# A change to a kernel

A Trainium2 kernel in raw Bass. Each change is traced through the code before it is run; then its result is given, and at the end why.

## The inputs

From the reference program:

~~~python
kernel_name = 'mk_perceiver_d2_seqx_r8_a295b5'
~~~

The reference program's inputs, by name, type and shape:

~~~text
x: float32 [16, 64, 512]
ctx_4096: float32 [16, 1601, 512]
L0_xattn_Wq: float32 [512, 512]
L0_xattn_Wk: float32 [512, 128]
L0_xattn_Wv: float32 [512, 128]
L0_xattn_Wo: float32 [512, 512]
L0_attn_A_log: float32 [512, 16]
L0_attn_D: float32 [512]
L0_attn_x_proj_w: float32 [48, 512]
L0_attn_dt_proj_w: float32 [512, 16]
L0_attn_dt_proj_b: float32 [512]
L0_ffn_w_gate: float32 [256, 512]
L0_ffn_s_wgate: float32 [256]
L0_ffn_w_up: float32 [256, 512]
L0_ffn_s_wup: float32 [256]
L0_ffn_w_down: float32 [512, 256]
L0_ffn_s_wdown: float32 [512]
L0_ffn_inv_gate: float32 [512]
L0_ffn_inv_up: float32 [512]
L0_ffn_inv_inter: float32 [256]
L1_xattn_Wq: float32 [1536, 512]
L1_xattn_Wk: float32 [384, 512]
L1_xattn_Wv: float32 [384, 512]
L1_xattn_Wo: float32 [512, 1536]
L1_attn_W_in: float32 [2048, 512]
L1_attn_conv_w: float32 [1024, 4]
L1_attn_conv_b: float32 [1024]
L1_attn_Wx: float32 [64, 1024]
L1_attn_dt_ln_w: float32 [32]
L1_attn_b_ln_w: float32 [16]
L1_attn_c_ln_w: float32 [16]
L1_attn_Wdt: float32 [1024, 32]
L1_attn_dt_bias: float32 [1024]
L1_attn_A: float32 [1024, 16]
L1_attn_D_param: float32 [1024]
L1_attn_W_out: float32 [512, 1024]
L1_ffn_W_base: float32 [512, 512]
L1_ffn_b_base: float32 [512]
L1_ffn_W_gate: float32 [8, 512]
L1_ffn_W_thr: float32 [512]
L1_ffn_b_thr: float32 [1]
L1_ffn_A_w: float32 [8, 16, 512]
L1_ffn_B_w: float32 [8, 512, 16]
~~~

## The kernel

This version passes the check below. Parts that the changes do not touch are left out, as marked.

~~~python
from contextlib import ExitStack
import concourse.bass as bass
from concourse import mybir
F32 = mybir.dt.float32
BF16 = mybir.dt.bfloat16
F32R = mybir.dt.float32r
ALU = mybir.AluOpType
ACT = mybir.ActivationFunctionType
AX_X = mybir.AxisListType.X
P = 128
B, S, D = 16, 64, 512
CTX = 1601
NPAIR = B // 2
DC = D // P
EPS = 1e-5
KT = (CTX + P - 1) // P
# ... lines 17 to 21 left out
    def sb(self, name, shape, dt=F32):
        return self.ctx.enter_context(self.nc.sbuf_tensor(f"{self.tag}_{name}", shape, dt))
    def ps(self, name, shape, dt=F32):
        return self.ctx.enter_context(self.nc.psum_tensor(f"{self.tag}_{name}", shape, dt))
# ... lines 26 to 48 left out
TOK = B * S
# ... lines 50 to 100 left out
class TileNorm:
    def __init__(self, nc, r, consts, X, XnT, bank, xn=None):
        self.nc, self.consts, self.X, self.XnT, self.bank = nc, consts, X, XnT, bank
        self.xn = r.sb("n_xn", [P, 2, D]) if xn is None else xn
# ... lines 105 to 115 left out
    def statistics_of(self, dve, tiles):
# ... lines 117 to 120 left out
        for k, t in enumerate(tiles):
# ... lines 122 to 152 left out
N_STATE = 16
HALF = TOK // 2
NR = 4
class Rows:
    def __init__(self, r, bc_scratch, total):
        self.B = r.sb("Bn", [P, NR, HALF])
        self.C = r.sb("Cn", [P, NR, HALF])
        self.scratch, self.total = bc_scratch, total
        self.b_in = [r.sem(f"b_in{n}") for n in range(NR)]
        self.c_in = [r.sem(f"c_in{n}") for n in range(NR)]
    def load_b(self, sp, q):
        sp.dma_start(self.B[:, q % NR, :], self.row(q, 0)).then_inc(self.b_in[q % NR], 16)
    def load_c(self, sp, q):
        sp.dma_start(self.C[:, q % NR, :], self.row(q, N_STATE)).then_inc(self.c_in[q % NR], 16)
# ... lines 167 to 188 stand in the diff
        hcp = r.sb("hcp", [P, NP, HALF])
        cleared, da_ready, dbx_ready = r.sem("cleared"), r.sem("da_ready"), r.sem("dbx_ready")
        scaled_ready, db_full = r.sem("scaled_ready"), r.sem("db_full")
        h_ready, hc_ready, summed = r.sem("h_ready"), r.sem("hc_ready"), r.sem("summed")
        hcp_ready = r.sem("hcp_ready")
        y_ready, gated = r.sem("y_ready"), r.sem("gated")
        STEPS = [(half, n, c) for half in range(2) for n in range(N_STATE) for c in range(CN)]
        LAST = {s: (half, c) for s, (half, n, c) in enumerate(STEPS) if n == N_STATE - 1}
        numbers = range(len(STEPS))
        on_dve = [s for s in numbers if not c_on_pool(*STEPS[s])]
        on_pool = [s for s in numbers if c_on_pool(*STEPS[s])]
        b_on_pe = [s for s in numbers if STEPS[s][2] in B_ON_PE]
        b_on_pool = [s for s in numbers if STEPS[s][2] not in B_ON_PE]
        nth_dve = {s: k for k, s in enumerate(on_dve)}
        nth_pool = {s: k for k, s in enumerate(on_pool)}
# ... lines 204 to 220 stand in the diff
            return sum(1 for s in steps if s < CN * k)
        def tokens(tile, c, half):
            return tile[:, c, bass.ts(half, HALF)]
        def ring_q(half, n):
            return q0 + N_STATE * half + n
        with nc.Block() as block:
            @block.sync
            def _(sp):
                for k in range(2 * N_STATE):
                    q = q0 + k + NR
                    if q < rows.total:
                        sp.wait_ge(dbx_ready, (CN - len(B_ON_PE)) * (k + 1))
                        rows.load_b(sp, q)
                        sp.wait_ge(hc_ready, of_first(on_dve, k + 1))
                        sp.wait_ge(hcp_ready, of_first(on_pool, k + 1))
                        rows.load_c(sp, q)
            @block.scalar
            def _(act):
                def times_b(m, i):
                    if m >= 3 and i == 0:
                        act.wait_ge(db_full, NB * (m - 2))
                    t = TILES * (m // N_STATE) + i
                    nc.scalar.activation(scaled[:, m % 3, i, :], duT[:, t, :], ACT.Copy,
# ... lines 244 to 260 stand in the diff
            def _(pool):
                def gated_output(s):
                    half, c = LAST[s]
                    pool.wait_ge(y_ready, nth_finish[s] + 1)
                    nc.gpsimd.tensor_tensor(tokens(out, c, half), tokens(out, c, half), tokens(gate, c, half),
                                            ALU.mult).then_inc(gated, 1)
                def times_b(s):
                    half, n, c = STEPS[s]
                    q, k = ring_q(half, n), nth_b[s]
                    if k >= NS:
                        pool.wait_ge(h_ready, b_on_pool[k - NS] + 1)
                    pool.wait_ge(rows.b_in[q % NR], 16 * (q // NR + 1))
                    nc.gpsimd.tensor_tensor(dBx[:, k % NS, :], tokens(du, c, half), rows.B[:, q % NR, :],
                                            ALU.mult).then_inc(dbx_ready, 1)
                def times_c(s):
                    half, n, c = STEPS[s]
                    q, k = ring_q(half, n), nth_pool[s]
                    pool.wait_ge(h_ready, s + 1)
                    if k >= NP:
                        pool.wait_ge(summed, nth_sum[on_pool[k - NP]] + 1)
# ... lines 281 to 307 stand in the diff
                    if s in nth_dve:
                        if nth_dve[s]:
                            dve.wait_ge(hc_ready, nth_dve[s])
                        to = h[:, :]
                    else:
                        k = nth_pool[s]
                        if k >= NP:
                            dve.wait_ge(hcp_ready, k - NP + 1)
                        to = h_sb[:, k % NP, :]
                    nc.vector.tensor_tensor_scan(to, decay(s), entering, 0.0,
                                                 ALU.mult, ALU.add).then_inc(h_ready, 1)
                def times_c(s):
                    half, n, c = STEPS[s]
                    q, k = ring_q(half, n), nth_dve[s]
                    dve.wait_ge(h_ready, s + 1)
                    if k >= NH:
                        dve.wait_ge(summed, nth_sum[on_dve[k - NH]] + 1)
                    dve.wait_ge(rows.c_in[q % NR], 16 * (q // NR + 1))
                    nc.vector.tensor_tensor(hc[:, k % NH, :], h[:, :], rows.C[:, q % NR, :],
                                            ALU.mult).then_inc(hc_ready, 1)
                def finish(s):
# ... lines 329 to 332 left out
                    if gate is not None and half:
                        dve.wait_ge(y_ready, nth_finish[s] + 1)
                        nc.vector.tensor_tensor(tokens(out, c, half), tokens(out, c, half), tokens(gate, c, half),
                                                ALU.mult).then_inc(gated, 1)
                for s in range(0, len(STEPS), 2):
                    scan(s)
                    scan(s + 1)
                    for e in (s, s + 1):
                        if e in nth_dve:
                            times_c(e)
                    for f in finishes:
                        if finished_at(f) in (s, s + 1):
                            finish(f)
                for f in finishes:
                    if finished_at(f) >= len(STEPS):
                        finish(f)
            @block.tensor
            def _(pe):
# ... lines 351 to 363 stand in the diff
                    if s in nth_dve:
                        pe.wait_ge(hc_ready, nth_dve[s] + 1)
                        product = hc[:, nth_dve[s] % NH, :]
                    else:
                        pe.wait_ge(hcp_ready, nth_pool[s] + 1)
                        product = hcp[:, nth_pool[s] % NP, :]
                    if half and n == 0:
# ... lines 371 to 379 stand in the diff
        r.restart()
def project_out(nc, consts, tag, X, XnT, o_scratch, rec_scratch, Wo, heads, hd):
    G = 4
    QT = 256
    with ExitStack() as stack:
        r = Region(nc, stack, tag)
        wo = r.sb("wo", [P, G, D])
        oT = r.sb("oT", [P, G, TOK])
        on = r.sb("on", [P, G, TOK])
        rec = r.sb("rec", [heads, G, TOK])
        sel = r.sb("sel", [heads, heads, hd])
        ps = r.ps("ps", [P, 4, 512])
# ... lines 392 to 395 left out
        o_in = [r.sem(f"o_in{n}") for n in range(TOK // QT)]
        spread, normed, full, added = r.sem("spread"), r.sem("normed"), r.sem("full"), r.sem("added")
        half_rows = heads * hd // 2
        with nc.Block() as block:
            @block.sync
            def _(sp):
                sp.dma_start(rec[:, :, :], rec_scratch).then_inc(rec_in, 16)
                for n in range(TOK // QT):
# ... lines 404 to 472 left out
def l0_attention(nc, consts, X, x_rows, ctx_in, Wq, Wk, Wv, k_scratch, q_scratch, o_scratch, den_scratch):
    H, G, HD = 8, 4, 16
    HQ = G * S
    HG = 4
    NPH = H // 2
    MROW = 2 * HD
    ROWS = 3 * HD + 2
    TILES = [(0, 4), (4, 3), (7, 3), (10, 3)]
    CH = [(P * k0, min(P * n, CTX - P * k0)) for k0, n in TILES]
# ... lines 482 to 486 left out
    STEPS = 2 * KT
# ... lines 488 to 506 left out
    with ExitStack() as stack:
# ... lines 508 to 541 left out
        def queries(sp, b):
            for o in range(2):
                for part, row in ((0, 0), (0, HD), (1, MROW + 2)):
                    at = slice(64 * o + row, 64 * o + row + HD)
                    sp.dma_start(Qst[b % 2][at, :, :].bitcast(F32), q_rows[part, o, :, b]
# ... lines 547 to 556 left out
        def step_body(first):
# ... lines 558 to 593 left out
            def split_context(pool, link, m):
# ... lines 595 to 600 left out
                hi, lo = (part[:, :, k0:k0 + w] for part in ctx_p)
                link(nc.gpsimd.tensor_copy(hi, land[:, c % 2, :, 0:w]))
                nc.gpsimd.tensor_tensor(lo, land[:, c % 2, :, 0:w], hi.bitcast(F32), ALU.subtract).then_inc(lo_ready, 1)
            def split_k(pool, link, b, c):
# ... lines 605 to 608 left out
                hi, lo = (Khl[:, c % 2, part, 0:w] for part in range(2))
                link(nc.gpsimd.tensor_copy(hi, Kf[:, c % 2, 0:w]))
                nc.gpsimd.tensor_tensor(lo, Kf[:, c % 2, 0:w], hi.bitcast(F32), ALU.subtract).then_inc(k_split, 1)
            def drain(act, key):
# ... lines 613 to 622 left out
                else:
                    t0, nt = TILES[c]
# ... lines 625 to 627 left out
            def read_maxima(dve, link, b, g, between=None):
# ... lines 629 to 637 left out
                part = [mpz[:, :, MROW + n:P:64] for n in range(2)]
                link(nc.vector.tensor_copy(part[0], nm[:, :, :]))
                nc.vector.tensor_tensor(part[1], nm[:, :, :], part[0].bitcast(F32), ALU.subtract).then_inc(mp_ready, 1)
# ... lines 641 to 673 left out
            def project(pe, key, passes):
# ... lines 675 to 678 left out
                if kind == "T":
                    for t in range(TILES[c4][1]):
# ... lines 681 to 704 left out
            def first_batch():
                with nc.Block() as block:
                    @block.sync
                    def _(sp):
# ... lines 709 to 714 left out
                        parts = [part[:, :, :, :].rearrange("p b g t -> p b (g t)").bitcast(F32) for part in (Qhi, Qlo)]
                        for b, units in ((slice(0, 1), G), (slice(1, B), 2 * G)):
                            for part, ready in ((0, hi_out), (1, lo_out)):
                                sp.wait_ge(ready, units)
                                sp.dma_start(q_scratch[part, :, b], parts[part][:, b]
# ... lines 720 to 743 left out
                    def _(act):
                        def high_queries(n):
                            half, g = divmod(n, G)
                            act.wait_ge(q_full, n + 1)
                            nc.scalar.activation(Qhi[:, B // 2 * half:B // 2 * half + B // 2, g, :],
                                                 psQ[:, n % 3, :].rearrange("p (b t) -> p b t", t=S), ACT.Copy
# ... lines 750 to 770 left out
                    def _(dve):
# ... lines 772 to 787 left out
                        for n in range(2 * G):
# ... lines 789 to 791 left out
                            nc.vector.tensor_tensor(Qlo[:, at, g, :], psQ[:, n % 3, :].rearrange("p (b t) -> p b t", t=S),
# ... lines 793 to 837 left out
            def all_batches():
                N = STEPS * B
                with nc.Block() as block:
                    @block.sync
                    def _(sp):
                        def save(s):
                            sp.wait_ge(o_copied, s + 1)
                            sp.dma_start(o_scratch[s % 2, :, :, bass.ts(s // 2, S)],
                                         OT[:, s % 2, :].rearrange("p (g t) -> p g t", t=S)).then_inc(o_out[s % 2], 16)
                            if s:
                                save_reciprocals(s - 1)
                        def save_reciprocals(s):
                            sp.wait_ge(inverted, s + 1)
                            sp.dma_start(den_scratch[HG * (s % 2):HG * (s % 2) + HG, :, bass.ts(s // 2, S)],
                                         RT[HD:P:32, s % 2, :].rearrange("p (g t) -> p g t", t=S)
# ... lines 853 to 855 left out
                        for j in range(B):
                            if j > 0:
                                sp.wait_ge(e_full, STEPS * j)
# ... lines 859 to 887 left out
                    def _(act):
# ... lines 889 to 894 left out
                        for n in range(N):
                            s, k = divmod(n, KT)
                            if k:
                                done, passes = projection(s // 2, s % 2, k - 1)
                                if done and (passes is None or passes[-1] == len(PASSES) - 1):
# ... lines 900 to 905 left out
                            nc.scalar.activation(probs[0:KW[k], n % NPR, :, :].rearrange("p h q -> p (h q)"),
                                                 psE[0:KW[k], :], ACT.Exp, scale=HD ** -0.5).then_inc(e_free, 1)
# ... lines 908 to 922 left out
                    def _(pe):
# ... lines 924 to 938 left out
                        def weigh(n):
# ... lines 940 to 944 left out
                            for c, (t0, nt) in enumerate(TILES):
# ... lines 946 to 974 left out
        with ExitStack() as inner:
            q = Region(nc, inner, "A0")
            XnT = q.sb("XnT", [P, DC, TOK])
# ... lines 978 to 996 left out
            for part in ctx_p + Kst:
                nc.gpsimd.memset(part[:, :, CTX:CTXP].bitcast(F32), 0.0)
            nc.gpsimd.memset(mpz[:, :, :].bitcast(F32), 0.0).then_inc(made, 1)
            Qhi = q.sb("Qhi", [P, B, G, S], F32R)
            Qlo = q.sb("Qlo", [P, B, G, S], F32R)
# ... lines 1002 to 1019 left out
def l0_mamba(nc, consts, X, A_log, Dw, xproj, dtw, dtb, bc_scratch, ffn_weights, project):
    R, CN = 16, D // P
    RN = R + 2 * N_STATE
    with ExitStack() as stack:
        r = Region(nc, stack, "B")
        XnT = r.sb("XnT", [P, DC, TOK])
        wx = r.sb("wx", [P, DC, RN])
        wdt = r.sb("wdt", [R, D])
        A = r.sb("A", [P, CN, N_STATE])
        Dd = r.sb("Dd", [P, CN])
        bias = r.sb("bias", [P, CN])
        xpT = r.sb("xpT", [RN, TOK])
        delta = r.sb("delta", [P, CN, TOK])
        du = r.sb("du", [P, CN, TOK])
        duT = r.sb("duT", [P, NPAIR, len(B_ON_PE) * P])
# ... lines 1035 to 1038 left out
        z_made, delta_made, du_made, b_out = r.sem("z_made"), r.sem("delta_made"), r.sem("du_made"), r.sem("b_out")
        ORDER = B_ON_PE + tuple(c for c in range(CN) if c not in B_ON_PE)
        t_full = r.sem("t_full")
        b_full, duT_full, duT_out = r.sem("b_full"), r.sem("duT_full"), r.sem("duT_out")
        for dst, src in ((wx[:, :, :], xproj), (wdt[:, :], dtw), (A[:, :, :], A_log), (Dd[:, :], Dw),
                         (bias[:, :], dtb)):
            nc.sync.dma_start(dst, src).then_inc(loaded, 16)
        project(XnT)
        ffn_weights.load()
# ... lines 1048 to 1053 stand in the diff
            with nc.Block() as block:
                @block.sync
                def _(sp):
                    sp.wait_ge(x_out, 2)
                    sp.dma_start(bc_scratch[:, :], xpT[R:RN, :]).then_inc(out_done, 16)
                    sp.wait_ge(out_done, 16)
                    for k in range(NR):
                        rows.load_b(sp, k)
                        rows.load_c(sp, k)
                @block.tensor
                def _(pe):
# ... lines 1065 to 1071 left out
                    for k, c in enumerate(ORDER):
                        if k == CN - 1:
# ... lines 1074 to 1078 left out
                        if k == 0:
                            for t in range(NPAIR):
                                last = nc.tensor.transpose(ps[:, 2 * ORDER[-1], RN * t:RN * t + RN],
                                                           xpT[:, bass.ts(t, P)], consts["ident"][0:RN, 0:RN])
                            last.then_inc(b_full, 1)
                    for k, c in enumerate(B_ON_PE):
                        pe.wait_ge(du_made, k + 1)
                        for t in range(NPAIR):
                            last = nc.tensor.transpose(ps[:, 2 * c + t // 4, bass.ts(t % 4, P)],
                                                       du[:, c, bass.ts(t, P)], consts["ident"][:, :])
                        last.then_inc(duT_full, 1)
                @block.vector
                def _(dve):
# ... lines 1092 to 1094 left out
                    for k, c in enumerate(ORDER):
                        dve.wait_ge(abs_made, k + 1)
                        nc.vector.tensor_scalar(delta[:, c, :], z_of(c), bias[:, c:c + 1], 0.0, ALU.add, ALU.max
                                                ).then_inc(z_made, 1)
                        if k == 0:
                            dve.wait_ge(b_full, 1)
                            nc.vector.tensor_copy(Bt[:, :, :], ps[:, 2 * ORDER[-1], 0:NPAIR * RN].rearrange(
                                "p (t n) -> p t n", n=RN)).then_inc(b_out, 1)
                    for k, c in enumerate(ORDER):
                        dve.wait_ge(z_made, k + 1)
# ... lines 1105 to 1118 stand in the diff
                @block.scalar
                def _(act):
                    act.wait_ge(loaded, 80)
                    nc.scalar.activation(A[:, :, :], A[:, :, :], ACT.Exp).then_inc(ach, 1)
                    act.wait_ge(ach, 1)
                    nc.scalar.mul(A[:, :, :], A[:, :, :], -1.0)
                    for k, c in enumerate(ORDER):
                        act.wait_ge(z_full, k + 1)
                        nc.scalar.activation(du[:, c, :], z_of(c), ACT.Abs, bias=bias[:, c:c + 1]).then_inc(abs_made, 1)
                    for k, c in enumerate(ORDER):
                        act.wait_ge(abs_made, k + 1)
                        nc.scalar.activation(du[:, c, :], du[:, c, :], ACT.Exp, scale=-1.0).then_inc(exp_made, 1)
# ... lines 1131 to 1136 stand in the diff
                                             ps[:, 2 * c:2 * c + 2, :].rearrange("p a (b n) -> p (a b) n", n=P), ACT.Copy
                                             ).then_inc(duT_out, 1)
            q.restart()
        yT = delta
        scan_states(nc, consts, "BS", delta, du, duT, lambda t, n: Bt[:, t, R + n:R + n + 1], A, rows, 0, CN, XnT, lambda c: Dd[:, c:c + 1], yT)
        acc = r.ps("acc", [P, CN, TOK])
        with nc.Block() as block:
            @block.vector
# ... lines 1145 to 1150 left out
            def _(pe):
                for t in range(NPAIR):
                    for c in range(CN):
# ... lines 1154 to 1192 left out
def l0_ffn(nc, consts, X, W):
# ... lines 1194 to 1196 left out
    with ExitStack() as stack:
# ... lines 1198 to 1221 left out
        with nc.Block() as block:
# ... lines 1223 to 1311 left out
            def _(act):
                def to_integers(t):
                    act.wait_ge(rs_ready, t + 1)
                    for g in range(2):
                        nc.scalar.activation(xs[:, t % 3, g, :], xs[:, t % 3, g, :], ACT.Copy, bias=ROUND,
                                             scale=rs[:, t, g:g + 1]).then_inc(rounded, 1)
                def transposed_out(t):
                    for g in range(2):
# ... lines 1320 to 1322 left out
                        nc.scalar.activation(qT[:, t % 2, g], columns(psT[:, g, :]), ACT.Copy, bias=-ROUND
# ... lines 1324 to 1330 left out
                def inner_to_integers(t):
                    act.wait_ge(rsi_ready, t + 1)
                    nc.scalar.activation(xi[:, t % 2, :], xi[:, t % 2, :], ACT.Copy, bias=ROUND,
                                         scale=rsi[:, t:t + 1]).then_inc(i_rounded, 1)
                def inner_transposed_out(t):
# ... lines 1336 to 1338 left out
                    nc.scalar.activation(qiT[:, t % 2], columns(psI[:, t % 2, 0:I]), ACT.Copy, bias=-ROUND
# ... lines 1340 to 1404 left out
def l1_attention(nc, consts, X, ctx_in, Wq, Wk, Wv, Wo, q_scratch, o_scratch, x_scratch, xn_scratch, l_scratch):
    H, G, HD, T = 4, 4, 96, 3
    M = T * G
    SL = CTX + S
# ... lines 1409 to 1414 left out
    NQ = G * S
    NU = NK // 2
    TILES = [(0, 4), (4, 3), (7, 3), (10, 3)]
    NC = len(TILES)
    CH = [(P * k0, P * n if k0 + n < LAST else SL - P * k0) for k0, n in TILES]
# ... lines 1420 to 1443 left out
    nth_y = {key: n for n, key in enumerate(Y)}
    nth_v = {key: n for n, key in enumerate(key for key in Y if key[0] == "V")}
    with ExitStack() as stack:
# ... lines 1447 to 1455 left out
        for c, (k0, w) in enumerate(CH):
# ... lines 1457 to 1491 left out
        def chunk_of(k):
            return max(c for c, (k0, n) in enumerate(TILES) if k0 <= k)
        def load_ctx(sp, j, c):
            k0, w = CH[c]
            if j:
                sp.wait_ge(y_full, nth_y[("V", j - 1, TILES[c][0] + TILES[c][1] - 1)] + 1)
# ... lines 1498 to 1504 left out
        def load_latents(sp, j):
            n, w = CTX - CH[NC - 1][0], CH[NC - 1][1]
            sp.dma_start(ctx_raw[NC - 1][:, :, n:w], xn_scratch[:, :, bass.ts(j, S)]
                         ).then_inc(landed[NC - 1], 16)
        def load_queries(sp, j):
            if j:
                sp.wait_ge(q_split, j)
            sp.dma_start(Qraw, q_view[:, :, bass.ts(j, S)]).then_inc(q_in, 16)
# ... lines 1513 to 1523 left out
        def split_queries(pool, link, j):
# ... lines 1525 to 1527 left out
            hi, lo = (part[:, :, :].rearrange("p t q -> p (t q)") for part in Q_parts[j % 2])
# ... lines 1529 to 1540 left out
        def keys_out(dve, link, j, c, t):
# ... lines 1542 to 1546 left out
            hi, lo = (part[:, t, k0:k0 + w] for part in K_parts)
# ... lines 1548 to 1554 left out
        def minus_maxima(dve, link, j):
            dve.wait_ge(x_free, NX * (j + 1))
            link(nc.vector.tensor_reduce(nm[:, :], mxc[:, :, :], axis=AX_X, op=ALU.max, negate=True))
            part = [mpz[:, :, n:P:32] for n in range(2)]
            src = nm[:, :].rearrange("p (a h) -> p a h", a=2)
            link(nc.vector.tensor_copy(part[0], src))
            nc.vector.tensor_tensor(part[1], src, part[0].bitcast(F32), ALU.subtract).then_inc(mp_ready, 1)
# ... lines 1562 to 1580 left out
        def keys(pe, j, c, t):
# ... lines 1582 to 1586 left out
            for n, (d, a, a2) in enumerate(PASSES):
# ... lines 1588 to 1590 left out
        def values(pe, j, k):
# ... lines 1592 to 1595 left out
            for n, (d, a, a2) in enumerate(PASSES):
# ... lines 1597 to 1599 left out
        def last_values(pe):
            to = place(pe, ("L",))
            parts = (left_hi, left_lo)
            for n, (d, a, a2) in enumerate(PASSES):
# ... lines 1604 to 1628 left out
        with ExitStack() as inner:
# ... lines 1630 to 1635 left out
            XnT = V[:, :, :, :].rearrange("p k h d -> p (k h d)")[:, 0:DC * TOK].rearrange("p (c t) -> p c t", c=DC)
            w_in = [q.sem(f"w_in{n}") for n in range(2)]
            wv_hi = q.sem("wv_hi")
            LSTEP = S // 8
            left_hi, left_lo = (part[:, :, :].rearrange("p t q -> p (t q)")[:, 0:DC * P]
                                .rearrange("p (c n) -> p c n", c=DC) for part in Q_parts[1])
            left_v = wraw[:, 0, 0, :]
            left_tokens = XnT[:, :, LSTEP - 1:TOK:LSTEP]
# ... lines 1644 to 1652 left out
            norm = TileNorm(nc, q, consts, X, XnT, lambda t: psE[:, t % H, :],
                            V[:, :, :, :].rearrange("p k h d -> p (k h d)")[:, DC * TOK:DC * TOK + 2 * D]
                            .rearrange("p (n d) -> p n d", n=2))
            N = 2 * M
            with nc.Block() as block:
# ... lines 1658 to 1685 left out
                def _(pool):
# ... lines 1687 to 1689 left out
                    for part in K_parts:
                        nc.gpsimd.memset(part[:, :, SL:even(SL)].bitcast(F32), 0.0)
                    for part in (ctx_hi, ctx_lo):
                        nc.gpsimd.memset(part[NC - 1][:, :, CH[NC - 1][1]:].bitcast(F32), 0.0)
# ... lines 1694 to 1796 left out
        OT = r.sb("OT", [P, M, 2, S])
# ... lines 1798 to 1808 left out
        with nc.Block() as block:
# ... lines 1810 to 1860 left out
            def _(act):
                def exponentials(j, n):
# ... lines 1863 to 1867 left out
                    nc.scalar.activation(probs[0:KR, N % NPR, :, :].rearrange("p h q -> p (h q)"),
                                         psE[0:KR, :, :].rearrange("p h q -> p (h q)"), ACT.Exp, scale=HD ** -0.5
# ... lines 1870 to 1888 left out
            def _(dve):
# ... lines 1890 to 1906 left out
                def normalise(j):
# ... lines 1908 to 1911 left out
                    nc.vector.tensor_tensor(OT[:, :, j % 2, :].rearrange("p (t g) q -> p t g q", t=T),
                                            psO[:, 0:T, :].rearrange("p t (g q) -> p t g q", g=G),
                                            recip[:, :].rearrange("p (g q) -> p g q", g=G).unsqueeze(1)
                                            .broadcast_to([P, T, G, S]), ALU.mult).then_inc(normed, 1)
# ... lines 1916 to 1952 left out
            def _(pe):
                def scores(j, n):
# ... lines 1955 to 1961 left out
                    for i in range(2):
                        k = 2 * n + i
                        for t in range(T):
                            for lhs, rhs in ((K_parts[0], hi), (K_parts[0], lo), (K_parts[1], hi)):
                                for h in range(H):
                                    rows = slice(32 * h, 32 * h + 32)
                                    nc.tensor.matmul(psE[0:KWD[k], h, bass.ts(i, NQ)], lhs[rows, t, K0[k]:K0[k] + KWD[k]],
                                                     rhs[rows, t, :], start=(t == 0 and lhs is K_parts[0] and rhs is hi),
# ... lines 1970 to 2060 left out
def l1_mamba(nc, consts, X, a, bc_scratch):
    DI, R, KC = 1024, 32, 4
# ... lines 2063 to 2065 left out
    PADDED = S + KC - 1
    CG = 4
    with ExitStack() as stack:
        r = Region(nc, stack, "E")
        U = r.sb("U", [P, C, TOK])
        Gt = r.sb("Gt", [P, C, TOK])
        PT_AT = 225248
        PT = nc.alloc_sbuf_tensor_at("E_PT", [P, TOK], F32, offset=PT_AT)
        PS = r.sb("PS", [P, TOK], F32R)
# ... lines 2075 to 2081 stand in the diff
            q = Region(nc, inner, "E1")
            NW = 2
            Xhi, Xlo = q.sb("Xhi", [P, DC, TOK], F32R), q.sb("Xlo", [P, DC, TOK], F32R)
# ... lines 2085 to 2091 stand in the diff
            lnw, eps, early = q.sb("lnw", [P, 1]), q.sb("eps", [P, 1]), q.sb("early", [P, 1])
            sq = raw[0:RN, 0, 0, :, :].rearrange("p c n -> p (c n)")
            rms = raw[:, 1, 0, :, :].rearrange("p c n -> p (c n)")
            COPIES = (0, RN, RN + R)
            wdt_zero, ws_hi, ws_made, pt_made, ps_hi = (q.sem("wdt_zero"), q.sem("ws_hi"), q.sem("ws_made"),
                                                        q.sem("pt_made"), q.sem("ps_hi"))
            wdt_in, silu_last = q.sem("wdt_in"), q.sem("silu_last")
            GROUPS = ((0, R), (R, R + N_STATE), (R + N_STATE, RN))
# ... lines 2100 to 2119 left out
            pairs = ((A[:, :, :], a["L1_attn_A"]),
                     (cols[:, :, :], a["L1_attn_cols"]))
            for dst, src in pairs:
                nc.sync.dma_start(dst, src).then_inc(loaded, 16)
            ps = q.ps("ps", [P, 3, TOK])
            psx = q.ps("psx", [P, TOK])
# ... lines 2126 to 2128 left out
            with nc.Block() as block:
                @block.tensor
                def _(pe):
                    def product(c, kind, half):
# ... lines 2133 to 2135 left out
                        for w, x in ((whi, Xhi), (whi, Xlo), (wlo, Xhi)):
                            for k in range(DC):
                                last = nc.tensor.matmul(ps[:, n % 3, bass.ts(half, 512)], w[:, c % NW, k, kind, :],
                                                        x[:, k, bass.ts(half, 512)],
                                                        start=(w is whi and x is Xhi and k == 0),
                                                        stop=(w is wlo and k == DC - 1))
# ... lines 2142 to 2180 left out
                def _(act):
# ... lines 2182 to 2192 left out
                    def sigmoid_u(c):
# ... lines 2194 to 2196 left out
                        nc.scalar.activation(eu[:, c % 2, :], U[:, c, :], ACT.Sigmoid).then_inc(sig_u, 1)
# ... lines 2198 to 2226 left out
                    nc.scalar.activation(early[:, :], eps[:, :], ACT.Ln)
                    act.wait_ge(ms_full, 2)
                    nc.scalar.activation(rms, ps[:, 1, :], ACT.Ln, bias=eps[:, :]).then_inc(ln_made, 1)
                    act.wait_ge(ln_made, 1)
                    nc.scalar.activation(rms, rms, ACT.Exp, scale=-0.5).then_inc(rms_made, 1)
# ... lines 2232 to 2236 left out
                def _(pool):
# ... lines 2238 to 2266 left out
                    for c in range(C - 1):
# ... lines 2268 to 2270 left out
                        nc.gpsimd.tensor_tensor(U[:, c, :], U[:, c, :], eu[:, c % 2, :], ALU.mult).then_inc(silu_u, 1)
                @block.vector
                def _(dve):
# ... lines 2274 to 2290 left out
                    for c in range(C):
                        dve.wait_ge(emptied["u"], c + 1)
                        z = U[:, c, :].rearrange("p (b t) -> p b t", b=B)
                        link(nc.vector.tensor_scalar(z, up[:, c % 2, :, 0:S], cols[:, c, 0:1],
                                                     cols[:, c, cb:cb + 1], ALU.mult, ALU.add))
                        for k in range(1, KC - 1):
                            link(nc.vector.scalar_tensor_tensor(z, up[:, c % 2, :, k:k + S], cols[:, c, k:k + 1], z,
                                                                ALU.mult, ALU.add))
                        nc.vector.scalar_tensor_tensor(z, up[:, c % 2, :, KC - 1:KC - 1 + S],
                                                       cols[:, c, KC - 1:KC], z, ALU.mult, ALU.add).then_inc(convd, 1)
# ... lines 2301 to 2304 left out
                    nc.vector.tensor_tensor(U[:, C - 1, :], U[:, C - 1, :], eu[:, (C - 1) % 2, :], ALU.mult
                                            ).then_inc(silu_last, 1)
                    dve.wait_ge(wx_in, 16 * 8)
                    dve.wait_ge(rms_made, 1)
                    for half in range(2):
                        nc.vector.scalar_tensor_tensor(PT[:, bass.ts(half, 512)], psx[:, bass.ts(half, 512)],
                                                       lnw[:, 0:1], rms[:, bass.ts(half, 512)], ALU.mult, ALU.mult
                                                       ).then_inc(pt_made, 1)
                    for half in range(2):
                        dve.wait_ge(ps_hi, half + 1)
                        rest = slice(RN + R, P)
# ... lines 2316 to 2321 stand in the diff
        wout = r.sb("wout", [P, C, D])
        w_loaded = r.sem("w_loaded")
        nc.sync.dma_start(wout[:, :, :], a["L1_attn_W_out"]).then_inc(w_loaded, 16)
        for g in range(C // CG):
            with ExitStack() as inner:
# ... lines 2327 to 2332 stand in the diff
                                                       q.sem("ln_made"))
                z_made, delta_made, du_made, t_full, t_out = (q.sem("z_made"), q.sem("delta_made"), q.sem("du_made"),
                                                              q.sem("t_full"), q.sem("t_out"))
                ORDER = B_ON_PE + tuple(c for c in range(CG) if c not in B_ON_PE)
                with ExitStack() as first:
                    acc = first.enter_context(nc.psum_tensor(f"E3{g}_z", [P, CG, TOK], F32))
                    with nc.Block() as block:
                        if g == 0:
# ... lines 2341 to 2347 left out
                        def _(pe):
                            for k, c in enumerate(ORDER):
                                if g == 0 and k == CG - 1:
                                    pe.wait_ge(t_out, 1)
                                for half in range(2):
                                    last = nc.tensor.matmul(acc[:, c, bass.ts(half, 512)],
                                                            ws[:, bass.ts(CG * g + c, P)],
                                                            PS[:, bass.ts(half, 512)], start=True, stop=True)
                                last.then_inc(z_full, 1)
                                if g == 0 and k == 0:
                                    for t in range(NPAIR):
                                        last = nc.tensor.transpose(acc[:, ORDER[-1], bass.ts(t, RN)],
# ... lines 2360 to 2362 left out
                            for k, c in enumerate(B_ON_PE):
                                pe.wait_ge(du_made, k + 1)
                                for t in range(NPAIR):
                                    last = nc.tensor.transpose(acc[:, c, bass.ts(t, P)], du[:, c, bass.ts(t, P)],
# ... lines 2367 to 2369 left out
                        def _(act):
                            for k, c in enumerate(ORDER):
                                act.wait_ge(z_full, k + 1)
                                nc.scalar.activation(du[:, c, :], acc[:, c, :], ACT.Abs,
                                                     bias=cols[:, CG * g + c, dtb:dtb + 1]).then_inc(abs_made, 1)
                            for k, c in enumerate(ORDER):
                                act.wait_ge(abs_made, k + 1)
                                nc.scalar.activation(du[:, c, :], du[:, c, :], ACT.Exp, scale=-1.0).then_inc(exp_made, 1)
# ... lines 2378 to 2383 stand in the diff
                                                     acc[:, c, :].rearrange("p (t n) -> p t n", n=P), ACT.Copy
# ... lines 2385 to 2391 stand in the diff
                        @block.vector
                        def _(dve):
                            for k, c in enumerate(ORDER):
                                dve.wait_ge(abs_made, k + 1)
                                nc.vector.tensor_scalar(delta[:, c, :], acc[:, c, :],
                                                        cols[:, CG * g + c, dtb:dtb + 1], 0.0,
                                                        ALU.add, ALU.max).then_inc(z_made, 1)
                                if g == 0 and k == 0:
                                    dve.wait_ge(t_full, 1)
                                    nc.vector.tensor_copy(pr[:, :, :], acc[:, ORDER[-1], 0:NPAIR * RN].rearrange(
                                        "p (t n) -> p t n", n=RN)).then_inc(t_out, 1)
                            for k, c in enumerate(ORDER):
                                dve.wait_ge(z_made, k + 1)
# ... lines 2405 to 2411 stand in the diff
                    q.restart()
                chunk = slice(CG * g, CG * g + CG)
                scan_states(nc, consts, f"ES{g}", delta, du, duT, lambda t, n: pr[:, t, R + n:R + n + 1], A[:, chunk, :], rows, 2 * N_STATE * g, CG, U[:, chunk, :],
                            lambda c: cols[:, CG * g + c, Dcol:Dcol + 1], U[:, chunk, :], Gt[:, chunk, :])
        def project(XnT):
            with ExitStack() as inner:
                q = Region(nc, inner, "E4")
                acc = q.ps("acc", [P, NPAIR, 512])
# ... lines 2420 to 2457 left out
def l1_ffn(nc, consts, X, a, project):
    E, R = 8, 16
    SCALING, MAX_THRESHOLD = 2.0, 0.125
    SM = E * R + E + 1
    with ExitStack() as stack:
        r = Region(nc, stack, "F")
        XnT = r.sb("XnT", [P, DC, TOK])
# ... lines 2465 to 2483 left out
        ps = r.ps("ps", [P, 8, 512])
# ... lines 2485 to 2490 left out
        with nc.Block() as block:
# ... lines 2492 to 2521 left out
            def _(act):
                act.wait_ge(lg_ready, 1)
                nc.scalar.activation(lg[:, :, :], lg[:, :, :], ACT.Exp).then_inc(ex_ready, 1)
# ... lines 2525 to 2568 left out
def phases(nc, consts, X, x_rows, a):
    k_scratch = nc.dram_tensor("k_scratch", (2, P, CTX), F32, kind="Internal").ap()
    q_scratch = nc.dram_tensor("q_scratch", (2, P, B, 256), F32, kind="Internal").ap()
    bc_scratch = nc.dram_tensor("bc_scratch", (2 * N_STATE, TOK), F32, kind="Internal").ap()
    den_scratch = nc.dram_tensor("den_scratch", (8, 4, TOK), F32, kind="Internal").ap()
    o_scratch = nc.dram_tensor("o0_scratch", (2, P, 4, TOK), F32, kind="Internal").ap()
# ... lines 2575 to 2584 left out
    l1_attention(nc, consts, X, a["ctx_4096"], a["L1_xattn_Wq"], a["L1_xattn_Wk"], a["L1_xattn_Wv"],
                 a["L1_xattn_Wo"], nc.dram_tensor("q1_scratch", (1536, TOK), F32, kind="Internal").ap(),
                 nc.dram_tensor("o1_scratch", (P, NPAIR, 12, P), F32, kind="Internal").ap(),
                 nc.dram_tensor("x_scratch", (P, NPAIR, D), F32, kind="Internal").ap(),
                 nc.dram_tensor("xn_scratch", (P, DC, TOK), F32, kind="Internal").ap(),
# ... lines 2590 to 2659 left out
def kernel(**inputs):
# ... lines 2661 to 2669 left out
    out = nc.dram_tensor("out", (B, S, D), F32, kind="ExternalOutput").ap()
# ... lines 2671 to 2673 left out
~~~

## The check

Each version is built for the chip and then run in the instruction-level simulator with its race detector on. The run must end, and the outputs must be finite and agree with the reference within bounds. A version can fail by a data race, a semaphore race, a deadlock, NaN or inf, wrong values, a read of memory that it has not written, or a refusal by the build. The simulator fills memory that was never written with NaN and refuses most reads of bytes that still belong to an earlier tile.

## Change 1, to the kernel above

~~~diff
--- before.py
+++ after.py
@@ -167,22 +167,20 @@
     def row(self, q, first):
         n, half = first + q % N_STATE, q // N_STATE % 2
         return self.scratch[n:n + 1, bass.ts(half, HALF)].broadcast_to([P, HALF])
-B_ON_PE = (0, 2)
+B_ON_PE = (0, 1, 2)
 def c_on_pool(half, n, c):
-    return c in (1, 3) or c == 2 and n % 2 == 1
+    return c > 0
 def scan_states(nc, consts, tag, delta, du, duT, b_col, A, rows, q0, CN, skip, skip_col, out, gate=None):
     with ExitStack() as stack:
         r = Region(nc, stack, tag)
-        NS, NH, NP = 4, 4, 3
+        NS, NH, NP, ND, NE = 2, 2, 4, 3, 3
         TILES = HALF // P
         NB = len(B_ON_PE)
-        NA = 3 - NB
         acc = r.ps("acc", [P, CN, HALF])
-        dA = r.ps("dA", [P, NA, HALF])
-        dA_sb = r.sb("dA_sb", [P, 2, HALF])
+        dA = r.sb("dA", [P, ND, HALF])
         h = r.ps("h", [P, HALF])
-        dB = r.ps("dB", [P, NB, HALF])
-        h_sb = r.sb("h_sb", [P, NP, HALF])
+        dB = r.ps("dB", [P, NE, HALF])
+        h_sb = du[:, 0:2, :].rearrange("p c (n t) -> p (c n) t", n=NP // 2)
         dBx = r.sb("dBx", [P, NS, HALF])
         scaled = r.sb("scaled", [P, 3, TILES, NB * P])
         hc = r.sb("hc", [P, NH, HALF])
@@ -204,17 +202,13 @@
         nth_pe = {s: k for k, s in enumerate(b_on_pe)}
         nth_b = {s: k for k, s in enumerate(b_on_pool)}
         def decay(s):
-            return dA_sb[:, nth_pe[s] % 2, :] if s in nth_pe else dA[:, nth_b[s] % NA, :]
-        def decay_ago(s):
-            if s in nth_pe:
-                return b_on_pe[nth_pe[s] - 2] if nth_pe[s] >= 2 else None
-            return b_on_pool[nth_b[s] - NA] if nth_b[s] >= NA else None
+            return dA[:, s % ND, :]
         def summed_at(s):
-            return s + (2 if s in nth_dve else 3)
+            return s + (2 if s in nth_dve else 4)
         sums = sorted(numbers, key=lambda s: (summed_at(s), s))
         nth_sum = {s: k for k, s in enumerate(sums)}
         def finished_at(s):
-            return s + (4 if STEPS[s][2] in B_ON_PE else 6)
+            return s + (4 if s in nth_dve else 7)
         finishes = sorted(LAST, key=lambda s: (finished_at(s), s))
         nth_finish = {s: k for k, s in enumerate(finishes)}
         def of_first(steps, k):
@@ -244,17 +238,17 @@
                                          scale=b_col(t, m % N_STATE)).then_inc(scaled_ready, 1)
                 pieces = [(m, i) for m in range(2 * N_STATE) for i in range(TILES)]
                 ahead = 0
-                for m, i in pieces[:2 * TILES]:
+                for m, i in pieces[:TILES]:
                     times_b(m, i)
                     ahead += 1
-                act.wait_ge(cleared, 2)
+                act.wait_ge(cleared, 1)
                 for s, (half, n, c) in enumerate(STEPS):
-                    if decay_ago(s) is not None:
-                        act.wait_ge(h_ready, decay_ago(s) + 1)
+                    if s >= ND:
+                        act.wait_ge(h_ready, s - ND + 1)
                     nc.scalar.activation(decay(s).rearrange("p (b t) -> p b t", t=S)[:, :, 1:S],
                                          tokens(delta, c, half).rearrange("p (b t) -> p b t", t=S)[:, :, 1:S],
                                          ACT.Exp, scale=A[:, c, n:n + 1]).then_inc(da_ready, 1)
-                    for m, i in pieces[ahead:ahead + 1]:
+                    for m, i in pieces[ahead:ahead + (2 if s < TILES else 1)]:
                         times_b(m, i)
                         ahead += 1
             @block.gpsimd
@@ -281,27 +275,24 @@
                     pool.wait_ge(rows.c_in[q % NR], 16 * (q // NR + 1))
                     nc.gpsimd.tensor_tensor(hcp[:, k % NP, :], h_sb[:, k % NP, :], rows.C[:, q % NR, :],
                                             ALU.mult).then_inc(hcp_ready, 1)
-                multiplied = 0
-                for k, s in enumerate(b_on_pool):
-                    if k >= NS:
-                        while on_pool[multiplied] <= b_on_pool[k - NS]:
-                            times_c(on_pool[multiplied])
-                            multiplied += 1
+                for s in b_on_pool[:NS]:
                     times_b(s)
-                    half, n, c = STEPS[s]
-                    if gate is not None and half and n in (3, 6, 9, 12) and c == 1:
+                for s, (half, n, c) in enumerate(STEPS):
+                    if s in nth_pool:
+                        times_c(s)
+                    if s in nth_b and nth_b[s] + NS < len(b_on_pool):
+                        times_b(b_on_pool[nth_b[s] + NS])
+                    if gate is not None and half and n in (3, 6, 9, 12) and c == CN - 1:
                         gated_output(CN * (N_STATE - 1) + n // 3 - 1)
-                for s in on_pool[multiplied:]:
-                    times_c(s)
             @block.vector
             def _(dve):
-                nc.vector.memset(dA[:, :, :], 0.0).then_inc(cleared, 1)
-                nc.vector.memset(dA_sb[:, :, :], 0.0).then_inc(cleared, 1)
+                nc.vector.memset(dA[:, :, :].rearrange("p k (b t) -> p k b t", t=S)[:, :, :, 0], 0.0
+                                 ).then_inc(cleared, 1)
                 def scan(s):
                     dve.wait_ge(da_ready, s + 1)
                     if s in nth_pe:
                         dve.wait_ge(db_full, nth_pe[s] + 1)
-                        entering = dB[:, nth_pe[s] % NB, :]
+                        entering = dB[:, nth_pe[s] % NE, :]
                     else:
                         dve.wait_ge(dbx_ready, nth_b[s] + 1)
                         entering = dBx[:, nth_b[s] % NS, :]
@@ -351,13 +342,13 @@
                 def entering(k):
                     m, j = k // NB, k % NB
                     pe.wait_ge(scaled_ready, TILES * (m + 1))
-                    if k >= NB:
-                        pe.wait_ge(h_ready, b_on_pe[k - NB] + 1)
+                    if k >= NE:
+                        pe.wait_ge(h_ready, b_on_pe[k - NE] + 1)
                     for i in range(TILES):
-                        last = nc.tensor.transpose(dB[:, k % NB, bass.ts(i, P)], scaled[:, m % 3, i, bass.ts(j, P)],
+                        last = nc.tensor.transpose(dB[:, k % NE, bass.ts(i, P)], scaled[:, m % 3, i, bass.ts(j, P)],
                                                    consts["ident"][:, :])
                     last.then_inc(db_full, 1)
-                for k in range(NB):
+                for k in range(NE):
                     entering(k)
                 def add(s):
                     half, n, c = STEPS[s]
@@ -371,9 +362,9 @@
                         pe.wait_ge(y_ready, nth_finish[s - CN] + 1)
                     nc.tensor.matmul(acc[:, c, :], consts["ident"][:, :], product, start=(n == 0),
                                      stop=(n == N_STATE - 1)).then_inc(summed, 1)
-                for s in range(len(STEPS) + 3):
-                    if s in nth_pe and nth_pe[s] + NB < len(b_on_pe):
-                        entering(nth_pe[s] + NB)
+                for s in range(len(STEPS) + 4):
+                    if s in nth_pe and nth_pe[s] + NE < len(b_on_pe):
+                        entering(nth_pe[s] + NE)
                     for e in sums:
                         if summed_at(e) == s:
                             add(e)
@@ -1048,6 +1039,7 @@
         rows = Rows(r, bc_scratch, 2 * N_STATE)
         with ExitStack() as inner:
             q = Region(nc, inner, "B1")
+            early = q.sb("early", [P, 1])
             ps = q.ps("ps", [P, 8, 512])
             def z_of(c):
                 return ps[:, 2 * c:2 * c + 2, :].rearrange("p a n -> p (a n)")
@@ -1105,14 +1097,14 @@
                         dve.wait_ge(ln_made, k + 1)
                         nc.vector.tensor_tensor(delta[:, c, :], delta[:, c, :], du[:, c, :], ALU.add
                                                 ).then_inc(delta_made, 1)
-                        if c in B_ON_PE:
+                        if c in B_ON_PE or k == CN - 1:
                             dve.wait_ge(delta_made, k + 1)
                             nc.vector.tensor_tensor(du[:, c, :], delta[:, c, :], XnT[:, c, :], ALU.mult
                                                     ).then_inc(du_made, 1)
                 @block.gpsimd
                 def _(pool):
                     ffn_weights.prepare(pool)
-                    for k, c in enumerate(ORDER):
+                    for k, c in enumerate(ORDER[:CN - 1]):
                         if c not in B_ON_PE:
                             pool.wait_ge(delta_made, k + 1)
                             nc.gpsimd.tensor_tensor(du[:, c, :], delta[:, c, :], XnT[:, c, :], ALU.mult)
@@ -1131,6 +1123,7 @@
                     for k, c in enumerate(ORDER):
                         act.wait_ge(exp_made, k + 1)
                         nc.scalar.activation(du[:, c, :], du[:, c, :], ACT.Ln, bias=1.0).then_inc(ln_made, 1)
+                    nc.scalar.activation(early[:, :], bias[:, 0:1], ACT.Exp)
                     for k, c in enumerate(B_ON_PE):
                         act.wait_ge(duT_full, k + 1)
                         nc.scalar.activation(duT[:, :, bass.ts(k, P)],
@@ -2075,7 +2068,6 @@
         A = r.sb("A", [P, C, N_STATE])
         cols = r.sb("cols", [P, C, KC + 3])
         ws = r.sb("ws", [P, DI], F32R)
-        duT = r.sb("duT", [P, NPAIR, len(B_ON_PE) * P])
         pr = r.sb("pr", [P, NPAIR, RN])
         Dcol, dtb, cb = KC + 2, KC + 1, KC
         with ExitStack() as inner:
@@ -2085,7 +2077,7 @@
             raw = q.sb("raw", [P, DC, 2, C, P])
             whi, wlo = q.sb("whi", [P, NW, DC, 2, P], F32R), q.sb("wlo", [P, NW, DC, 2, P], F32R)
             up = q.sb("up", [P, 2, B, PADDED])
-            eu = duT[:, :, :].rearrange("p t n -> p (t n)").rearrange("p (n t) -> p n t", n=2)
+            eu = q.sb("eu", [P, 2, TOK])
             wdt = q.sb("wdt", [P, DI])
             wx = q.sb("wx", [P, C, P])
             share = q.sb("share", [RN, P])
@@ -2316,6 +2308,7 @@
                         nc.vector.tensor_tensor(PS[rest, bass.ts(half, 512)], PT[rest, bass.ts(half, 512)],
                                                 PS[rest, bass.ts(half, 512)].bitcast(F32), ALU.subtract)
             q.restart()
+        duT = r.sb("duT", [P, NPAIR, len(B_ON_PE) * P])
         out_done = r.sem("out_done")
         nc.sync.dma_start(bc_scratch[:, :], PT[R:RN, :]).then_inc(out_done, 16)
         rows = Rows(r, bc_scratch, 2 * N_STATE * (C // CG))
@@ -2327,6 +2320,7 @@
                 q = Region(nc, inner, f"E3{g}")
                 delta = q.sb("delta", [P, CG, TOK])
                 du = q.sb("du", [P, CG, TOK])
+                early = q.sb("early", [P, 1])
                 assert nc.sbuf_base <= PT_AT
                 duT_full, duT_out = q.sem("duT_full"), q.sem("duT_out")
                 z_full, abs_made, exp_made, ln_made = (q.sem("z_full"), q.sem("abs_made"), q.sem("exp_made"),
@@ -2378,6 +2372,7 @@
                             for k, c in enumerate(ORDER):
                                 act.wait_ge(exp_made, k + 1)
                                 nc.scalar.activation(du[:, c, :], du[:, c, :], ACT.Ln, bias=1.0).then_inc(ln_made, 1)
+                            nc.scalar.activation(early[:, :], cols[:, 0, 0:1], ACT.Exp)
                             for k, c in enumerate(B_ON_PE):
                                 act.wait_ge(duT_full, k + 1)
                                 nc.scalar.activation(duT[:, :, bass.ts(k, P)],
@@ -2385,7 +2380,7 @@
                                                      ).then_inc(duT_out, 1)
                         @block.gpsimd
                         def _(pool):
-                            for k, c in enumerate(ORDER):
+                            for k, c in enumerate(ORDER[:CG - 1]):
                                 if c not in B_ON_PE:
                                     pool.wait_ge(delta_made, k + 1)
                                     nc.gpsimd.tensor_tensor(du[:, c, :], delta[:, c, :], U[:, CG * g + c, :], ALU.mult)
@@ -2405,7 +2400,7 @@
                                 dve.wait_ge(ln_made, k + 1)
                                 nc.vector.tensor_tensor(delta[:, c, :], delta[:, c, :], du[:, c, :], ALU.add
                                                         ).then_inc(delta_made, 1)
-                                if c in B_ON_PE:
+                                if c in B_ON_PE or k == CG - 1:
                                     dve.wait_ge(delta_made, k + 1)
                                     nc.vector.tensor_tensor(du[:, c, :], delta[:, c, :], U[:, CG * g + c, :],
                                                             ALU.mult).then_inc(du_made, 1)
~~~

### Trace

1. The diff in order, without judgement.
 - `B_ON_PE` becomes `(0, 1, 2)` and `c_on_pool` becomes `c > 0`.
 - `scan_states`: `NS, NH, NP, ND, NE = 2, 2, 4, 3, 3`. `dA` moves from PSUM to SBUF with 3 slots, `dA_sb` goes, `dB` has 3 banks, and `h_sb` becomes a view of `du[:, 0:2, :]`.
 - `decay`, `summed_at` (+4 for Pool) and `finished_at` (+7) change, and `decay_ago` goes.
 - Scalar: 4 pieces ahead instead of 8, two per step while `s < TILES`, `cleared` 1.
 - Pool: a plain loop over `STEPS`.
 - Vector: one strided memset.
 - PE: `NE` in place of `NB`, and a loop to `len(STEPS) + 4`.
 - Both mambas: an `early` Exp, and `du` of the last chunk moves from Pool to Vector.
 - `l1_mamba`: `duT` is allocated after E1, and `eu` becomes its own tensor.

2. PSUM space. `acc` takes 4 banks of 2 KiB, `h` 1 and `dB` 3, which makes 8 of 8. Both callers leave the earlier 8-bank tensor first (`q` in l0, `first` in l1). It fits.

3. SBUF space. The old scan buffers are 4096+6144+8192+12288+8192+6144 = 45056 bytes. The new ones are `dA` 6144, `dBx` 4096, `scaled` 18432, `hc` 4096 and `hcp` 8192 = 40960. `duT` grows from 8192 to 12288, so the scan peak is level, apart from one 4-byte column of `early` in l1. In E1 the 8192 of `duT` leaves and `eu` adds 8192: level. `PT_AT` 225248 is asserted after `delta`, `du` and `early`. The printed tensors of E there sum to about 154 KB, plus X and the constants. Outside the scan `duT` holds 4096 bytes more; the totals of the later FFN regions are left out.

4. Does `h_sb` over `du[:, 0:2, :]` destroy a live value? The view has c stride 1024 and n stride 512, so the four slots are contiguous 512-element runs. Readers of `du` in the scan: `times_b` on Pool reads `tokens(du, c, half)` only for `b_on_pool`, which is c = 3, outside the view. Chunks 0, 1 and 2 enter through `duT`, filled in the preceding Block from transposes. Slot reuse: the scan waits `hcp_ready >= k - NP + 1`, the product that read slot k-4. The alias closes.

5. Is `dA` written wherever it is read? The memset covers `[:, :, :, 0]`, 3 x 8 columns per partition. Scalar writes columns 1 to 63 of each 64 after `act.wait_ge(cleared, 1)`. The scan waits `da_ready >= s + 1`, which follows `cleared`, so the memset is also ordered before the scan, although both run on Vector. Reuse: at s >= 3 Scalar waits `h_ready >= s - 2`, meaning scan s-3 is complete, and that scan used slot s % 3. Covered.

6. Operand legality. For c < 3 the scan takes `dA` (SBUF) and `dB` (PSUM). For c = 3 it takes `dA` and `dBx`, both SBUF from partition 0. The Trainium skill's PSUM page allows a Vector instruction at most one tensor input from PSUM, and that holds. Pool's `times_c` reads `h_sb` in SBUF, and `h` in PSUM is read only by Vector's `times_c`. Legal.

7. `scaled` and the transposes. After the prologue 4 pieces are done. Steps 0 to 3 add 8 (12, so m = 0, 1, 2), and afterwards step s issues piece s+8. At s = 4 piece 12 is m = 3 and waits `db_full >= 3`; PE's prologue `range(NE)` supplies k = 0, 1, 2 from `scaled_ready >= 4`. At s = 4n the wait is `db_full >= 3n`, whose last transpose k = 3n-1 is issued at PE step 4n-6 after scan 4n-6. Scalar has already seen `h_ready >= 4n-2`. In the other direction, PE at step 4n+2 needs m = n+1, pieces through 4n+7, issued at Scalar step 4n-1. All 128 pieces are out by s = 119. No cycle here.

8. `dB` slots: PE waits `h_ready >= b_on_pe[k-3] + 1` before overwriting bank k % 3, and Vector waits `db_full >= nth_pe + 1`. A bank is never written while it is read.

9. Could Pool's product ring lock with PE's lag of 4? At s = 4n+1, k = 3n needs the sum of step 4n-5, at PE step 4n-1. At 4n+2 it needs 4n-3, PE step 4n+1, whose transpose waits scan 4n+1. At 4n+3 it needs 4n-2, PE step 4n+2, whose transpose waits scan 4n+2. In return, scan 4n+2 waits `hcp_ready >= 3n-2`, product 4n-3, already issued by Pool before 4n+2. In PE step 4n+2 the sort puts 4n-2 before the Vector product 4n, so the required count does not include 4n. The suspected cycle does not form.

10. `hc` with 2 slots: `times_c` of step 4n waits the sum of step 4n-8, PE step 4n-6, needing scan 4n-6 and earlier products. Vector has issued scan 4n+1 by then. Closed. `h` itself: the next c = 0 scan waits `hc_ready >= nth_dve`.

11. Half change. `finished_at` gives 60→64, 61→68, 62→69, 63→70. PE's first adds of half 1 are 64 at 66, 65 at 69, 66 at 70 and 67 at 71, each waiting `y_ready` of s-4. Finish 61 needs PE step 65, 62 step 66 and 63 step 67; step 66 also holds add 64, waiting only for finish 60 at Vector's s = 64. In Vector's s = 68 pass, scan 69 needs `hcp_ready >= 48`, which is product 63. In pass 70, scan 71 needs 50, product 66, which waits the sum of 61. Nothing waits on a later finish. The inside of `finish` is partly left out; its calls follow the sums.

12. End: the last sum is 127+4 = 131, inside `range(132)`. Finishes 124 to 127 have `finished_at` 128, 132, 133, 134 and run after the loop. For a fixed c the sums stay in order of n, so `start=(n == 0)` comes first in its own bank.

13. Row ring. `load_b` waits `dbx_ready >= k + 1`, one c = 3 product per n. `load_c` waits `hc_ready` k+1 and `hcp_ready` 3(k+1). Pool at 4n+3 needs B row n+2, loaded at k = n-2. Rows 32 to 35 for the second group come from k = 28 to 31 of the first. Consistent.

14. Pool's `times_b` for k >= 2 waits `h_ready` of the scan two back, just seen by `times_c`. `gated_output` runs at half 1, n = 3, 6, 9, 12, after `y_ready` of 60 to 63 is due at Vector step 70, while its first call is at s = 79.

15. Producers of `du`: c = 3 is now made by Vector after `ln_made` and `delta_made`, and `du_made` reaches 4 while PE waits for at most 3. Pool's loop over `ORDER[:CN - 1]` emits nothing. PE overwrites z banks only after `du_made`, which follows both z readers. `early` reads `bias` or `cols`, loaded before, and nothing reads `early`. The names `B1_early`, `E30_early` and `E31_early` differ from `E1_early`.

16. Weighing. No printed line shows an unordered access, a closed wait loop or an unwritten read. The riskiest access is the scan writing `h_sb` inside `du`; it is closed by `b_on_pool` being c = 3 alone and by the `hcp_ready` wait. The remaining doubt is space in left-out regions that hold 4 KiB more. The forecast is a pass.

Verdict before the run: it passes the check (chance of passing: 86 in 100).

### Result

The version passed the check. It also gave the right result on a Trainium2 chip.

## Why change 1 passed

A near version was refused by the build:

~~~text
AssertionError: tensor_tensor_scan: data0 and data1 cannot both be in PSUM
  line 1136, in l0_mamba: scan_states(nc, consts, "BS", delta, du, duT, lambda t, n: Bt[:, t, R + n:R + n + 1], A, rows, 0, CN, XnT, lambda c: Dd[:, c:c + 1], yT)
  line 288, in scan_states: @block.vector
  line 331, in _: scan(s)
  line 310, in scan: nc.vector.tensor_tensor_scan(to, decay(s), entering, 0.0,
~~~

From that version to this one (the hunks that bear on the fault; 5 others are left out):

~~~diff
--- before.py
+++ after.py
@@ -174,13 +174,12 @@
     with ExitStack() as stack:
         r = Region(nc, stack, tag)
-        NS, NH, NP, ND, NE = 2, 2, 4, 3, 2
+        NS, NH, NP, ND, NE = 2, 2, 4, 3, 3
         TILES = HALF // P
         NB = len(B_ON_PE)
         acc = r.ps("acc", [P, CN, HALF])
-        dA = r.ps("dA", [P, 1, HALF])
-        dA_sb = r.sb("dA_sb", [P, ND - 1, HALF])
+        dA = r.sb("dA", [P, ND, HALF])
         h = r.ps("h", [P, HALF])
         dB = r.ps("dB", [P, NE, HALF])
-        h_sb = r.sb("h_sb", [P, NP, HALF])
+        h_sb = du[:, 0:2, :].rearrange("p c (n t) -> p (c n) t", n=NP // 2)
         dBx = r.sb("dBx", [P, NS, HALF])
         scaled = r.sb("scaled", [P, 3, TILES, NB * P])
@@ -204,5 +203,5 @@
         nth_b = {s: k for k, s in enumerate(b_on_pool)}
         def decay(s):
-            return dA[:, 0, :] if s % ND == ND - 1 else dA_sb[:, s % ND, :]
+            return dA[:, s % ND, :]
         def summed_at(s):
             return s + (2 if s in nth_dve else 4)
~~~

The easiest place to break was the operand pair of `tensor_tensor_scan(to, decay(s), entering, 0.0, ...)`. The deciding rule is in the message: `data0 and data1 cannot both be in PSUM`. The Trainium skill's PSUM page gives the chip side: of two PSUM tensor inputs to a Vector instruction, the second reads as zeros with no error.

In the near version `decay` returned the PSUM tile `dA[:, 0, :]` when `s % ND == ND - 1`. With `B_ON_PE = (0, 1, 2)`, every step with c < 3 takes `entering` from `dB`, which is PSUM. At s = 2, c is 2 and 2 % 3 = 2, so both operands are PSUM. Steps 0 and 1 used `dA_sb`.

Here `dA = r.sb("dA", [P, ND, HALF])` holds all three decay slots in SBUF, and `decay` returns only those. The scan then has one PSUM input for c < 3 and none for c = 3, where `dBx` is SBUF. The bank freed goes to `dB`: 4 + 1 + 3 = 8.

The kernel before change 1 paired `dA_sb` with `dB` and PSUM `dA` with `dBx`.

The view of `du` as `h_sb` is safe because Pool's `times_b` reads only chunk 3, and slot reuse waits on `hcp_ready`.

The trace in hindsight. The forecast was right. Step 6 decided it: `dA` in SBUF against `dB` in PSUM leaves one PSUM input, where the near version had two at s = 2. Recounted: 45056 and 40960 bytes, 8 banks, piece 127 at s = 119, product 63 as index 47, last sum at 131. Step 16 ranked the `du` alias as riskiest, where the near run points to the operand pair of step 6. The pass settles step 3's open doubt about space in left-out regions, and step 11's about the left-out part of `finish` as far as the simulator checks it; the chip's right result is a separate observation.

To carry over. When a change moves more inputs of a two-tensor Vector scan into PSUM, list for each step residue where both inputs live; a ring split between SBUF and PSUM must not meet a PSUM partner in its PSUM slot.
